# A change to a kernel

A Trainium2 kernel in raw Bass. Each change is traced through the code before it is run; then its result is given, and at the end why.

## The kernel

This version passes the check below. Parts that the changes do not touch are left out, as marked.

~~~python
import concourse.bass as bass
from concourse import mybir
from contextlib import ExitStack
def gnn_stack_kernel(
    nc, x, src, dst, edge_attr, W0, root, gamma, beta, W_l, W_r, att, bias1,
    gW0, gb0, gW1, gb1, gW2, gb2, W3, b3, out,
):
    fp32 = mybir.dt.float32
    bf16 = mybir.dt.bfloat16
    i32 = mybir.dt.int32
    ALU = mybir.AluOpType
    ACT = mybir.ActivationFunctionType
    AX = mybir.AxisListType.X
    P = 128
    N, F = x.shape
    E = src.shape[0]
    D = edge_attr.shape[1]
    KS = W0.shape[0]
    T = (N + P - 1) // P
    TF = N // P
    NR = N - TF * P
    J = 4
    S = 8
    SD = 4
    GE = J * P
    NG = -(-E // (GE * S)) * S
    IT = NG // S
    NB = -(-NG * J // P)
    CH = NB * P
# ... lines 30 to 35 left out
    BIG = 1.0e30
# ... lines 37 to 41 left out
    dst_rows = nc.dram_tensor("dst_rows", (CH * P,), fp32).ap()
    bounds_dram = nc.dram_tensor("bounds_dram", (NB * P // J * 2,), i32).ap()
    ctx = ExitStack()
    with ctx:
        def sb(name, shape, dt=fp32):
            return ctx.enter_context(nc.sbuf_tensor(name, shape, dt))
        def pb(name, cols):
            return ctx.enter_context(nc.psum_tensor(name, [P, cols], fp32))
        def sem(name):
            return ctx.enter_context(nc.semaphore(name))
        X = sb("X", [P, T * F])
        H = sb("H", [P, T * F])
        A = sb("A", [P, T * F])
        R = sb("R", [P, T * F])
        Q = sb("Q", [P, T * 3 * F], bf16)
        Xv, Hv, Av, Rv = (a[:, :].rearrange("p (t f) -> p t f", f=F) for a in (X, H, A, R))
        Qv = Q[:, :].rearrange("p (t s f) -> p t s f", s=3, f=F)
        srci = sb("srci", [P, CH], i32)
        dstf = sb("dstf", [P, CH])
        idx_ring = sb("idx_ring", [P, S * J], i32)
        gath = sb("gath", [P, S * J * P])
        bounds = sb("bounds", [1, NB * P // J * 2], i32)
        gath_spline = gath[:, :].rearrange("p (s j c) -> p s j c", s=S, j=J)[:, :, :, 0:F]
        gath_gat = gath[:, :].rearrange("p (s j c) -> p s j c", s=S, j=J)
        gath_sum = gath[:, :].bitcast(bf16).rearrange("p (s j c) -> p s j c", s=S, j=J)[:, :, :, 0:3 * F]
        ident = sb("ident", [P, P])
        ones = sb("ones", [P, P])
        iota_row = sb("iota_row", [P, P])
        tile_base = sb("tile_base", [P, T])
        node_no = sb("node_no", [P, T])
# ... lines 72 to 74 left out
        w_spline = sb("w_spline", [P, KS // 2 * F])
# ... lines 76 to 82 left out
        att_mat = sb("att_mat", [P, P])
        stage = sb("stage", [P, TG * P])
        hT = sb("hT", [P, TG * P])
        cnt = sb("cnt", [P, T])
        rdeg = sb("rdeg", [P, T])
        dinv = sb("dinv", [P, T])
        mx = sb("mx", [P, T])
        den = sb("den", [P, T])
# ... lines 91 to 97 stand in the diff
        raw_dst = A[:, 0:NB * P].bitcast(i32).rearrange("p (b e) -> p b e", b=NB)
        raw_src = A[:, NB * P:2 * NB * P].bitcast(i32).rearrange("p (b e) -> p b e", b=NB)
        rawf_dst = A[:, 2 * NB * P:3 * NB * P].rearrange("p (b e) -> p b e", b=NB)
        raw_att = R[:, 0:NB * P * D].rearrange("p (b e) -> p b e", b=NB)
# ... lines 102 to 123 stand in the diff
        raw_clear = sem("raw_clear")
        pool_const = sem("pool_const")
        pool_step = sem("pool_step")
        rows_float = sem("rows_float")
        rows_stored = sem("rows_stored")
# ... lines 129 to 132 left out
        bounds_loaded = sem("bounds_loaded")
        link_sem = sem("link_sem")
        node_act = sem("node_act")
        node_vec = sem("node_vec")
        layer_in = sem("layer_in")
# ... lines 138 to 145 stand in the diff
        bn_sum = sem("bn_sum")
        table_rows = sem("table_rows")
        table_ready = sem("table_ready")
        staged = sem("staged")
        prod_t = sem("prod_t")
# ... lines 151 to 154 left out
        idx_ready = [sem(f"idx_ready{s}") for s in range(S)]
        gathered = [sem(f"gathered{s}") for s in range(S)]
        slot_free = [sem(f"slot_free{s}") for s in range(S)]
        bc_ready = [sem(f"bc_ready{s}") for s in range(SD)]
        bc_free = [sem(f"bc_free{s}") for s in range(SD)]
# ... lines 160 to 181 stand in the diff
        block = ctx.enter_context(nc.Block())
        SPLINE, GAT, GCN, SAGE = 0, 1, 2, 5
        G_ROOT, G_GAT, G_GCN, G_SAGE = 0, NT, 2 * NT, 5 * NT
        def vec(k, cols=F):
            return vecs[:, k * F:k * F + cols]
        def over_tiles(ap):
            return ap.unsqueeze(1).to_broadcast([P, T, F])
        def over_features(ap):
            return ap.unsqueeze(2).to_broadcast([P, T, F])
        def wait_apart(eng, register, semaphore, target):
            eng.reg_mov(register, target)
            eng.wait_ge(loaded_edges, 16 * 9)
            eng.wait_ge(semaphore, register)
        def group_bounds(eng, i, regs):
            eng.load(regs, bounds[0:1, bass.ds(i * 2 * S, 2 * S)])
        def tiles(eng, regs, s):
# ... lines 198 to 203 stand in the diff
            for raw, lst in ((raw_dst, dst), (raw_src, src)):
                full = EB * P * P
                sp.dma_start(raw[:, 0:EB, :], lst[0:full].rearrange("(b r e) -> r b e", b=EB, r=P)).then_inc(loaded_edges, 16)
                sp.dma_start(raw[0:ER, EB, :], lst[full:full + ER * P].rearrange("(r e) -> r e", e=P)).then_inc(loaded_edges, 16)
                sp.dma_start(raw[ER:ER + 1, EB, 0:EL], lst[full + ER * P:E].rearrange("(r e) -> r e", r=1)).then_inc(loaded_edges, 16)
            ea = edge_attr.rearrange("e d -> (e d)")
            full = EB * P * P * D
            sp.dma_start(raw_att[:, 0:EB, :], ea[0:full].rearrange("(b r e) -> r b e", b=EB, r=P)).then_inc(loaded_edges, 16)
            sp.dma_start(raw_att[0:ER, EB, :], ea[full:full + ER * P * D].rearrange("(r e) -> r e", r=ER)).then_inc(loaded_edges, 16)
            sp.dma_start(raw_att[ER:ER + 1, EB, 0:EL * D], ea[full + ER * P * D:E * D].rearrange("(r e) -> r e", r=1)).then_inc(loaded_edges, 16)
            sp.dma_start(Xv[:, 0:TF, :], x[0:TF * P, :].rearrange("(t p) f -> p t f", p=P)).then_inc(loaded_nodes, 16)
            sp.dma_start(Xv[0:NR, TF, :], x[TF * P:N, :]).then_inc(loaded_nodes, 16)
            sp.wait_ge(rows_float, 1)
            sp.dma_start(dst_rows.rearrange("(b r e) -> r b e", b=NB, r=P), rawf_dst).then_inc(rows_stored, 16)
            sp.wait_ge(bounds_ready, 1)
# ... lines 219 to 228 stand in the diff
                            sp.wait_ge(bc_free[s % SD], i * (S // SD) + (s // SD + 1))
                            row = dst_rows[bass.ds(i * (S * GE) + s * GE, GE)]
                            sp.dma_start(dst_bc[:, s % SD, :],
# ... lines 232 to 253 stand in the diff
            sp.wait_ge(stored, 32)
        @block.gpsimd
        def _(pool):
            nc.gpsimd.memset(ident[:, :], 0.0).then_inc(pool_step, 1)
            nc.gpsimd.memset(ones[:, :], 1.0).then_inc(pool_step, 1)
            nc.gpsimd.iota(iota_row[:, :], [[1, P]], base=0, channel_multiplier=0,
                           allow_small_or_imprecise_dtypes=True).then_inc(pool_step, 1)
            nc.gpsimd.iota(tile_base[:, :], [[P, T]], base=0, channel_multiplier=0,
                           allow_small_or_imprecise_dtypes=True).then_inc(pool_step, 1)
            nc.gpsimd.iota(node_no[:, :], [[P, T]], base=0, channel_multiplier=1,
                           allow_small_or_imprecise_dtypes=True).then_inc(pool_step, 1)
            pool.wait_ge(pool_step, 5)
            nc.gpsimd.affine_select(out=ident[:, :], in_=ident[:, :], compare_op=ALU.not_equal, fill=1.0,
                                    base=0, pattern=[[-1, P]], channel_multiplier=1).then_inc(pool_const, 1)
            pool_count = pool.alloc_register("pool_count")
            def edge_pass(table, dest, done, tables_stored):
                wait_apart(pool, pool_count, table_ready, tables_stored)
                with pool.Fori(0, IT) as i:
                    for s in range(S):
                        wait_apart(pool, pool_count, idx_ready[s], (i + done + 1) * 16)
                        for j in range(J):
                            nc.gpsimd.indirect_dma_start(
                                out=dest[:, s, j, :], out_offset=None, in_=table,
                                in_offset=bass.IndirectOffsetOnAxis(ap=idx_ring[:, s * J + j:s * J + j + 1], axis=0),
                            ).then_inc(gathered[s], 16)
# ... lines 279 to 284 left out
        def _(act):
# ... lines 286 to 307 left out
            def stage_tiles(parts, first):
                K = sum(p.shape[2] for p in parts)
                to = stage[:, 0:TG * K].rearrange("p (t k) -> p t k", k=K)
                with act.Fori(0, NT) as i:
                    act.wait_ge(prod_t, i + (first + 1))
                    at = 0
                    for part in parts:
                        k = part.shape[2]
                        nc.scalar.activation(to[:, :, at:at + k], part[:, bass.ds(i * TG, TG), :], ACT.Copy).then_inc(staged, 1)
                        at += k
            regs = [act.alloc_register(f"act_bound{k}") for k in range(2 * S)]
            visit = act.alloc_register("act_visit")
# ... lines 320 to 332 stand in the diff
            node_step(bn[:, 3 * F:4 * F], bn[:, 3 * F:4 * F], ACT.Sqrt)
            node_step(H[:, :], H[:, :], ACT.Exp)
            layernorm_steps()
# ... lines 336 to 355 stand in the diff
                stage_tiles([Hv], layer * NT + G_GCN)
                act.wait_ge(split_ask, layer * 2 + 1)
                nc.scalar.activation(Qv[:, :, 0, :], Rv, ACT.Copy).then_inc(split_done, 1)
                act.wait_ge(split_ask, layer * 2 + 2)
                nc.scalar.activation(Qv[:, :, 1, :], Hv, ACT.Copy).then_inc(split_done, 1)
            layernorm_steps()
            node_step(Hv, Qv[:, :, 0, :], ACT.Copy)
            node_step(Rv, Qv[:, :, 1, :], ACT.Copy)
            act.wait_ge(layer_in, 6)
            stage_tiles([Av, Hv], G_SAGE)
        @block.tensor
        def _(pe):
# ... lines 368 to 372 left out
            for n, (rows, k) in enumerate(jobs):
                if n >= 2:
                    pe.wait_ge(set_e, n - 1)
                nc.tensor.transpose(psA[:, (n % 2) * 512:(n % 2) * 512 + P], rows, ident[:, :]).then_inc(set_t, 1)
            nc.tensor.transpose(psB[0:NB, 0:P], cmm[:, 0:NB], ident[:, :]).then_inc(set_t, 1)
            nc.tensor.transpose(psB[0:NB, 512:512 + P], cmm[:, NB:2 * NB], ident[:, :]).then_inc(set_t, 1)
            pe.wait_ge(loaded_params, 16 * 18)
            nc.tensor.transpose(psC[:, 0:F], w3_raw[:, :], ident[0:F, 0:F]).then_inc(set_t, 1)
            pe_count = pe.alloc_register("pe_count")
            def product(K, w, NW, first, parts=1, staged_before=None):
                with pe.Fori(0, NT) as i:
                    wait_apart(pe, pe_count, staged, i * parts + (staged_before + parts))
                    for k in range(TG):
                        ins = nc.tensor.transpose(psA[0:K, k * P:(k + 1) * P], stage[:, k * K:(k + 1) * K], ident[:, :])
                    ins.then_inc(prod_t, 1)
                    pe.wait_ge(prod_te, i + (first + 1))
                    for k in range(TG):
                        ins = nc.tensor.matmul(psB[:, k * NW:(k + 1) * NW], hT[0:K, k * P:(k + 1) * P], w, start=True, stop=True)
                    ins.then_inc(prod_m, 1)
            regs = [pe.alloc_register(f"pe_bound{k}") for k in range(2 * S)]
# ... lines 393 to 446 stand in the diff
                    group_bounds(pe, i, regs)
                    for s in range(S):
                        pe.wait_ge(gathered[s], (i + done + 1) * (16 * J))
                        with tiles(pe, regs, s):
                            pe.reg_add(visit, visit, 1)
                            pe.wait_ge(oh16_ready, visit)
                            for j in range(J):
                                for part in range(3):
                                    ins = nc.tensor.matmul(psD[:, 0:F], oh16v[:, j, :], gath_sum[:, s, j, part * F:(part + 1) * F],
                                                           start=(j == 0 and part == 0), stop=(j == J - 1 and part == 2))
                            ins.then_inc(sum16_ready, 1)
            with pe.Fori(0, 3) as layer:
                wait_apart(pe, pe_count, w_ready, layer + 1)
                with pe.Fori(0, NT) as i:
                    wait_apart(pe, pe_count, staged, layer * NT + i + (2 * NT + 1))
                    for k in range(TG):
                        ins = nc.tensor.transpose(psA[0:F, k * P:(k + 1) * P], stage[:, k * F:(k + 1) * F], ident[:, :])
                    ins.then_inc(prod_t, 1)
                    pe.wait_ge(prod_te, layer * NT + i + (G_GCN + 1))
                    for k in range(TG):
                        ins = nc.tensor.matmul(psB[:, k * F:(k + 1) * F], hT[0:F, k * P:(k + 1) * P], w_cur[:, :], start=True, stop=True)
                    ins.then_inc(prod_m, 1)
# ... lines 469 to 472 left out
        def _(dve):
            chain = [0]
            def link(ins):
                chain[0] += 1
                ins.then_inc(link_sem, 1)
                dve.wait_ge(link_sem, chain[0])
# ... lines 479 to 483 left out
            dve.wait_ge(loaded_edges, 16 * 9)
# ... lines 485 to 490 left out
            for n in range((2 + D) * NB):
# ... lines 492 to 495 left out
                if n < NB:
                    V.tensor_copy(dstf[:, at], ps).then_inc(set_e, 1)
# ... lines 498 to 503 left out
            link(V.tensor_scalar(hat[:, :, :, 0], hat[:, :, :, 1], -1.0, 1.0, ALU.mult, ALU.add))
# ... lines 505 to 507 left out
            V.tensor_reduce(bf[:, :, 0], psB[0:NB, 0:P].rearrange("b (g j) -> b g j", j=J), AX, ALU.min)
            link(V.tensor_reduce(bf[:, :, 1], psB[0:NB, 512:512 + P].rearrange("b (g j) -> b g j", j=J), AX, ALU.max))
            link(V.tensor_scalar(bf[:, :, 0], bf[:, :, 0], float(T * P - 1), None, ALU.min))
            link(V.tensor_tensor(bf[:, :, 1], bf[:, :, 1], bf[:, :, 0], ALU.max))
            link(V.tensor_copy(bnd_i[:, :], bnd_f[:, :]))
            link(V.tensor_scalar(bnd_i[:, :], bnd_i[:, :], 7, None, ALU.arith_shift_right))
# ... lines 514 to 519 stand in the diff
            link(V.memset(cnt[:, :], 0.0))
            for semaphore in slot_free + bc_free + [prod_t]:
                V.engine_nop().then_inc(semaphore, 1)
            asked = [0]
            def ask_act(ins):
                asked[0] += 1
                ins.then_inc(node_vec, 1)
                dve.wait_ge(node_act, asked[0])
            def layernorm_relu():
                link(V.tensor_reduce(s1[:, :], Xv, AX, ALU.add))
                link(V.tensor_scalar(s1[:, :], s1[:, :], 1.0 / F, None, ALU.mult))
                ask_act(V.tensor_tensor(Rv, Xv, over_features(s1[:, :]), ALU.subtract))
                link(V.tensor_reduce(s2[:, :], Hv, AX, ALU.add))
                ask_act(V.tensor_scalar(s2[:, :], s2[:, :], 1.0 / F, EPS, ALU.mult, ALU.add))
                link(V.reciprocal(s2[:, :], s2[:, :]))
                return V.scalar_tensor_tensor(Hv, Rv, 0.0, over_features(s2[:, :]), ALU.max, ALU.mult)
            regs = [dve.alloc_register(f"dve_bound{k}") for k in range(2 * S)]
            visit = dve.alloc_register("dve_visit")
            dve.reg_mov(visit, 0)
            def free_slot(s):
                V.engine_nop().then_inc(slot_free[s], 1)
            dve.wait_ge(loaded_nodes, 32)
            layernorm_relu().then_inc(table_rows, 1)
# ... lines 543 to 548 stand in the diff
                    col = i * (S * J) + s * J
                    h3 = hat[:, bass.ds(col, J), :, :]
                    V.tensor_tensor(hat2, h3[:, :, 1, :].unsqueeze(3).to_broadcast([P, J, 2, 2]),
                                    h3[:, :, 0, :].unsqueeze(2).to_broadcast([P, J, 2, 2]), ALU.mult).then_inc(hat2_ready, 1)
                    dve.wait_ge(hat2_ready, i * S + (s + 1))
                    V.tensor_tensor(hat8, h3[:, :, 2, :].unsqueeze(3).to_broadcast([P, J, 2, 4]),
                                    hat2.rearrange("p j a b -> p j (a b)").unsqueeze(2).to_broadcast([P, J, 2, 4]),
# ... lines 556 to 574 stand in the diff
                    V.tensor_copy(hT[0:K, :], psA[0:K, 0:TG * P]).then_inc(prod_te, 1)
                    dve.wait_ge(prod_m, i + first + 1)
                    evac(i)
            link(V.engine_nop())
            link(V.tensor_scalar(s1[:, :], cnt[:, :], 1.0, None, ALU.max))
            V.reciprocal(rdeg[:, :], s1[:, :])
            ask_act(V.tensor_scalar(s2[:, :], cnt[:, :], 1.0, None, ALU.add))
            V.reciprocal(dinv[:, :], s2[:, :])
            link(V.engine_nop())
            link(V.tensor_tensor(Av, Av, over_features(rdeg[:, :]), ALU.mult))
            def root_out(i):
                at = Av[:, bass.ds(i * TG, TG), :]
                V.tensor_tensor(at, at, psB[:, 0:TG * F].rearrange("p (t f) -> p t f", f=F), ALU.add)
            product_steps(G_ROOT, F, root_out)
            link(V.engine_nop())
            V.tensor_reduce(bn[:, 0:F], Av.rearrange("p t f -> p f t"), AX, ALU.add).then_inc(bn_ask, 1)
# ... lines 591 to 595 left out
            V.tensor_reduce(bn[:, F:2 * F], Hv.rearrange("p t f -> p f t"), AX, ALU.add).then_inc(bn_ask, 1)
# ... lines 597 to 604 left out
            link(V.scalar_tensor_tensor(A[:, :], A[:, :], 0.0, H[:, :], ALU.max, ALU.add))
            link(V.scalar_tensor_tensor(X[:, :], A[:, :], -1.0, X[:, :], ALU.add, ALU.add))
            layernorm_relu().then_inc(layer_in, 1)
            def gat_out(i):
                ps = psB[:, 0:TG * 2 * F].rearrange("p (t a f) -> p t a f", a=2, f=F)
                V.tensor_copy(Av[:, bass.ds(i * TG, TG), :], ps[:, :, 0, :])
                V.tensor_copy(Rv[:, bass.ds(i * TG, TG), :], ps[:, :, 1, :])
            product_steps(G_GAT, F, gat_out)
            V.engine_nop().then_inc(table_rows, 1)
            link(V.engine_nop())
            link(V.tensor_tensor(H[:, :], A[:, :], R[:, :], ALU.add))
            link(V.scalar_tensor_tensor(H[:, :], H[:, :], SLOPE, H[:, :], ALU.mult, ALU.max))
            link(V.tensor_tensor(Hv, Hv, over_tiles(vec(ATT)), ALU.mult))
# ... lines 618 to 651 stand in the diff
            link(V.tensor_tensor(X[:, :], X[:, :], A[:, :], ALU.add))
            link(V.tensor_tensor(Xv, Xv, over_tiles(vec(B1)), ALU.add))
            layernorm_relu().then_inc(layer_in, 1)
            dve.reg_mov(visit, 0)
            def sum_pass():
                with dve.Fori(0, IT) as i:
                    group_bounds(dve, i, regs)
                    for s in range(S):
                        col = i * (S * J) + s * J
                        with tiles(dve, regs, s) as t:
                            dve.reg_add(visit, visit, 1)
                            V.scalar_tensor_tensor(oh16v, iota_row[:, :].unsqueeze(1).to_broadcast([P, J, P]),
                                                   tile_base[:, bass.ds(t, 1)],
                                                   dstf[:, bass.ds(col, J)].unsqueeze(2).to_broadcast([P, J, P]),
                                                   ALU.add, ALU.is_equal).then_inc(oh16_ready, 1)
                            dve.wait_ge(sum16_ready, visit)
# ... lines 668 to 670 left out
            with dve.Fori(0, 3) as layer:
                count = [0]
                def layer_link(ins):
                    count[0] += 1
                    ins.then_inc(layer_sem, 1)
                    dve.wait_ge(layer_sem, layer * LINKS + count[0])
                V.tensor_copy(w_cur[:, :], w_gcn[:, bass.ds(layer * F, F)]).then_inc(w_ready, 1)
# ... lines 678 to 682 left out
                V.engine_nop().then_inc(split_ask, 1)
                dve.wait_ge(split_done, layer * 2 + 1)
                V.tensor_tensor(Hv, Rv, Qv[:, :, 0, :], ALU.subtract).then_inc(split_ask, 1)
                dve.wait_ge(split_done, layer * 2 + 2)
# ... lines 687 to 699 left out
            V.tensor_tensor(Qv[:, :, 2, :], Rv, Qv[:, :, 1, :], ALU.subtract).then_inc(table_rows, 1)
# ... lines 701 to 704 left out
            V.tensor_tensor(Av, Av, over_features(rdeg[:, :]), ALU.mult).then_inc(layer_in, 1)
# ... lines 706 to 709 left out
            V.engine_nop().then_inc(out_ready, 1)
# ... lines 711 to 728 left out
~~~

## The check

Each version is built for the chip and then run in the instruction-level simulator with its race detector on. The run must end, and the outputs must be finite and agree with the reference within bounds. A version can fail by a data race, a semaphore race, a deadlock, NaN or inf, wrong values, a read of memory that it has not written, or a refusal by the build. The simulator fills memory that was never written with NaN and refuses most reads of bytes that still belong to an earlier tile.

## Change 1, to the kernel above

~~~diff
--- before.py
+++ after.py
@@ -91,7 +91,6 @@
         s1 = sb("s1", [P, T])
         s2 = sb("s2", [P, T])
         bn = sb("bn", [P, 4 * F])
-        small = sb("small", [P, 8])
         cmm = sb("cmm", [P, 2 * NB])
         bnd_f = sb("bnd_f", [NB, 2 * P // J])
         bnd_i = sb("bnd_i", [NB, 2 * P // J], i32)
@@ -102,22 +101,36 @@
         rawf_src = H[:, 0:NB * P].rearrange("p (b e) -> p b e", b=NB)
         wmin = H[:, NB * P:2 * NB * P].rearrange("p (b e) -> p b e", b=NB)
         hat = Q[:, 0:NG * J * D * 4].bitcast(fp32).rearrange("p (c d w) -> p c d w", d=D, w=2)
-        z = R[:, 0:J * KS * F].rearrange("p (j k f) -> p j k f", j=J, k=KS)
-        o = J * KS * F
+        z = R[:, 0:2 * J * KS * F].rearrange("p (w j c) -> p w j c", w=2, j=J)
+        o = 2 * J * KS * F
         oh32 = R[:, o:o + GE].rearrange("p (j n) -> p j n", j=J)
-        zt = R[:, o + GE:o + 2 * GE]
-        hat2 = R[:, o + 2 * GE:o + 2 * GE + 4 * J].rearrange("p (j a b) -> p j a b", a=2, b=2)
-        hat8 = R[:, o + 2 * GE + 4 * J:o + 2 * GE + 12 * J].rearrange("p (j a b) -> p j a b", a=2, b=4)
+        zs = R[:, o + GE:o + 2 * GE]
+        zt = R[:, o + 2 * GE:o + 3 * GE]
+        o += 3 * GE
+        hat2 = R[:, o:o + 4 * J].rearrange("p (j a b) -> p j a b", a=2, b=2)
+        hat8 = R[:, o + 4 * J:o + 12 * J].rearrange("p (j a b) -> p j a b", a=2, b=4)
         Q32 = Q[:, :].bitcast(fp32)
         dst_bc = Q32[:, 0:SD * GE].rearrange("p (s e) -> p s e", s=SD)
-        oT, neg, sT, em, pr, prT = (Q32[:, (SD + k) * GE:(SD + k + 1) * GE] for k in range(6))
-        xr_t = Q32[:, (SD + 6) * GE:(SD + 6) * GE + P].rearrange("p (a f) -> p a f", a=2)
+        o = SD * GE
+        oT = Q32[:, o:o + 4 * GE]
+        neg = Q32[:, o + 4 * GE:o + 5 * GE]
+        sT = Q32[:, o + 5 * GE:o + 7 * GE]
+        o += 7 * GE
+        em, pr, prT = (Q32[:, o + k * GE:o + (k + 1) * GE] for k in range(3))
+        xr_t = Q32[:, o + 3 * GE:o + 3 * GE + P].rearrange("p (a f) -> p a f", a=2)
+        floor = sb("floor", [P, 1])
+        neg_max = sb("neg_max", [P, 1])
+        diff = sb("diff", [P, 1])
+        gmax = sb("gmax", [P, 1])
+        decay = sb("decay", [P, 4])
+        row_sum = sb("row_sum", [P, 4])
         oh16 = sb("oh16", [P, GE], bf16)
         oh16v = oh16[:, :].rearrange("p (j n) -> p j n", j=J)
         psA = pb("psA", 1024)
         psB = pb("psB", 1024)
         psC = pb("psC", 512)
         psD = pb("psD", 512)
+        psE = pb("psE", 512)
         loaded_edges = sem("loaded_edges")
         loaded_nodes = sem("loaded_nodes")
         loaded_params = sem("loaded_params")
@@ -138,8 +151,6 @@
         layer_sem = sem("layer_sem")
         split_ask = sem("split_ask")
         split_done = sem("split_done")
-        mask_ready = sem("mask_ready")
-        att_sum = sem("att_sum")
         oh16_ready = sem("oh16_ready")
         sum16_ready = sem("sum16_ready")
         bn_ask = sem("bn_ask")
@@ -160,22 +171,29 @@
         hat2_ready = sem("hat2_ready")
         hat8_ready = sem("hat8_ready")
         z_ready = sem("z_ready")
+        oh_ready = [sem(f"oh_ready{j}") for j in range(J)]
+        oh_used = [sem(f"oh_used{j}") for j in range(J)]
+        zs_ready = sem("zs_ready")
+        zsT_ready = sem("zsT_ready")
         zt_ready = sem("zt_ready")
-        zt_moved = sem("zt_moved")
-        oh_ready = sem("oh_ready")
-        sum_ready = sem("sum_ready")
+        spline_sum = sem("spline_sum")
+        spline_added = sem("spline_added")
+        mask_ready = sem("mask_ready")
         xr_ready = sem("xr_ready")
         s_ready = sem("s_ready")
-        relu_ready = sem("relu_ready")
-        copy_ready = sem("copy_ready")
+        sT_ready = sem("sT_ready")
         e_ready = sem("e_ready")
+        neg_ready = sem("neg_ready")
         gmax_ready = sem("gmax_ready")
         new_max = sem("new_max")
         diff_ready = sem("diff_ready")
-        scale_ready = sem("scale_ready")
+        max_kept = sem("max_kept")
         p_ready = sem("p_ready")
         pT_ready = sem("pT_ready")
         pT_moved = sem("pT_moved")
+        att_sum = sem("att_sum")
+        att_added = sem("att_added")
+        visits_init = sem("visits_init")
         layer_done = sem("layer_done")
         out_ready = sem("out_ready")
         stored = sem("stored")
@@ -198,6 +216,21 @@
             lo = eng.snap(regs[2 * s], min_val=0, max_val=T - 1)
             hi = eng.snap(regs[2 * s + 1], min_val=1, max_val=T)
             return eng.Fori(lo, hi)
+        def registers(eng, name, n):
+            regs = [eng.alloc_register(f"{name}{k}") for k in range(n)]
+            for r in regs:
+                eng.reg_mov(r, 0)
+            return regs
+        def shift(eng, regs, value):
+            for k in range(len(regs) - 1, 0, -1):
+                eng.reg_mov(regs[k], regs[k - 1])
+            eng.reg_mov(regs[0], value)
+        def turn(eng, reg, step, size):
+            eng.reg_alu(reg, reg, step, ALU.add)
+            eng.reg_alu(reg, reg, size - 1, ALU.bitwise_and)
+        def ring(eng, reg, width, size):
+            return bass.ds(eng.snap(reg, min_val=0, max_val=size - width), width)
+        LAG = 4
         @block.sync
         def _(sp):
             sp.wait_ge(raw_clear, 1)
@@ -219,10 +252,10 @@
             sp.dma_start(bounds_dram.rearrange("(b g) -> b g", b=NB), bnd_i[:, :]).then_inc(bounds_stored, 16)
             sp.wait_ge(bounds_stored, 16)
             sp.dma_start(bounds[:, :], bounds_dram.rearrange("(a g) -> a g", a=1)).then_inc(bounds_loaded, 16)
-            def edge_pass(done, with_dst=False):
+            def edge_pass(done, early, with_dst=False):
                 with sp.Fori(0, IT) as i:
                     for s in range(S):
-                        sp.wait_ge(slot_free[s], i + (done + 1))
+                        sp.wait_ge(slot_free[s], i + (done + 1 + (early if s >= LAG else 0)))
                         sp.dma_start(idx_ring[:, s * J:(s + 1) * J],
                                      srci[:, bass.ds(i * (S * J) + s * J, J)]).then_inc(idx_ready[s], 16)
                         if with_dst:
@@ -232,22 +265,22 @@
                                          row.rearrange("(a e) -> a e", a=1).to_broadcast([P, GE])).then_inc(bc_ready[s % SD], 16)
             sp.wait_ge(table_rows, 1)
             sp.dma_start(spline_tab.rearrange("(t p) f -> p t f", p=P), Hv).then_inc(table_ready, 16)
-            edge_pass(SPLINE * IT)
+            edge_pass(SPLINE * IT, 1)
             sp.wait_ge(table_rows, 2)
             rows = gat_tab.rearrange("(t p) (a f) -> p t a f", p=P, a=2)
             for a in range(2):
                 sp.dma_start(rows[:, :, a, :], Av).then_inc(table_ready, 16)
             sp.wait_ge(rows_stored, 16)
-            edge_pass(GAT * IT, with_dst=True)
+            edge_pass(GAT * IT, 2, with_dst=True)
             split_rows = sum_tab.rearrange("(t p) c -> p t c", p=P)
             Qrows = Q[:, :].rearrange("p (t c) -> p t c", t=T)
             with sp.Fori(0, 3) as layer:
                 sp.wait_ge(table_rows, layer + 3)
                 sp.dma_start(split_rows, Qrows).then_inc(table_ready, 16)
-                edge_pass(layer * IT + GCN * IT)
+                edge_pass(layer * IT + GCN * IT, 2)
             sp.wait_ge(table_rows, 6)
             sp.dma_start(split_rows, Qrows).then_inc(table_ready, 16)
-            edge_pass(SAGE * IT)
+            edge_pass(SAGE * IT, 2)
             sp.wait_ge(out_ready, 1)
             sp.dma_start(out[0:TF * P, :].rearrange("(t p) f -> p t f", p=P), Xv[:, 0:TF, :]).then_inc(stored, 16)
             sp.dma_start(out[TF * P:N, :], Xv[0:NR, TF, :]).then_inc(stored, 16)
@@ -320,13 +353,23 @@
             act.reg_mov(visit, 0)
             layernorm_steps()
             act.wait_ge(bounds_loaded, 16)
+            psum_at = act.alloc_register("act_psum_at")
+            act.reg_mov(psum_at, 0)
+            def spline_visit():
+                act.reg_add(visit, visit, 1)
+                old = ring(act, psum_at, GE, 2 * GE)
+                act.wait_ge(oh_used[J - 1], visit)
+                nc.scalar.activation(zs, psA[:, old], ACT.Copy).then_inc(zs_ready, 1)
+                act.wait_ge(zsT_ready, visit)
+                nc.scalar.activation(zt, psB[:, 0:GE], ACT.Copy).then_inc(zt_ready, 1)
+                turn(act, psum_at, GE, 2 * GE)
             with act.Fori(0, IT) as i:
                 group_bounds(act, i, regs)
                 for s in range(S):
                     with tiles(act, regs, s):
-                        act.reg_add(visit, visit, 1)
-                        act.wait_ge(zt_ready, visit)
-                        nc.scalar.activation(zt, psA[:, 0:GE], ACT.Copy).then_inc(zt_moved, 1)
+                        spline_visit()
+            with act.Fori(0, 2):
+                spline_visit()
             node_step(s2[:, :], s2[:, :], ACT.Sqrt)
             stage_tiles([Hv], G_ROOT)
             node_step(A[:, :], H[:, :], ACT.Square)
@@ -336,20 +379,31 @@
             act.wait_ge(layer_in, 1)
             stage_tiles([Hv], G_GAT)
             act.reg_mov(visit, 0)
+            old_at = act.alloc_register("act_old_at")
+            col = act.alloc_register("act_col")
+            act.reg_mov(old_at, 0)
+            act.reg_mov(col, 3)
+            def gat_visit(t):
+                act.reg_add(visit, visit, 1)
+                act.wait_ge(mask_ready, visit)
+                act.wait_ge(s_ready, visit)
+                nc.scalar.activation(xr_t, Rv[:, bass.ds(t, 1), :].to_broadcast([P, 2, F]), ACT.Copy).then_inc(xr_ready, 1)
+                act.wait_ge(pT_ready, visit)
+                nc.scalar.activation(prT, psC[:, 0:GE], ACT.Copy).then_inc(pT_moved, 1)
+                act.wait_ge(diff_ready, visit)
+                c = ring(act, col, 1, 4)
+                nc.scalar.activation(decay[:, c], diff[:, :], ACT.Exp)
+                nc.scalar.activation(pr, em, ACT.Exp, bias=neg_max[:, :], accum_out=row_sum[:, c]).then_inc(p_ready, 1)
+                nc.scalar.activation(neg, oT[:, ring(act, old_at, GE, 4 * GE)], ACT.Copy, bias=-BIG, scale=BIG).then_inc(neg_ready, 1)
+                turn(act, old_at, GE, 4 * GE)
+                turn(act, col, 1, 4)
             with act.Fori(0, IT) as i:
                 group_bounds(act, i, regs)
                 for s in range(S):
                     with tiles(act, regs, s) as t:
-                        act.reg_add(visit, visit, 1)
-                        act.wait_ge(mask_ready, visit)
-                        nc.scalar.activation(xr_t, Rv[:, bass.ds(t, 1), :].to_broadcast([P, 2, F]), ACT.Copy).then_inc(xr_ready, 1)
-                        act.wait_ge(s_ready, visit)
-                        nc.scalar.activation(sT[0:F, :], psA[0:F, 0:GE], ACT.Relu).then_inc(relu_ready, 1)
-                        act.wait_ge(diff_ready, visit)
-                        nc.scalar.activation(small[:, 3:4], small[:, 2:3], ACT.Exp).then_inc(scale_ready, 1)
-                        nc.scalar.activation(pr, em, ACT.Exp, bias=small[:, 1:2], accum_out=small[:, 4:5]).then_inc(p_ready, 1)
-                        act.wait_ge(pT_ready, visit)
-                        nc.scalar.activation(prT, psC[:, 0:GE], ACT.Copy).then_inc(pT_moved, 1)
+                        gat_visit(t)
+            with act.Fori(0, LAG) as t:
+                gat_visit(t)
             layernorm_steps()
             with act.Fori(0, 3) as layer:
                 act.wait_ge(layer_in, layer + 2)
@@ -393,54 +447,97 @@
             visit = pe.alloc_register("pe_visit")
             pe.reg_mov(visit, 0)
             pe.wait_ge(bounds_loaded, 16)
+            psum_at, sum_at, cnt_at = (pe.alloc_register(f"pe_{n}") for n in ("psum_at", "sum_at", "cnt_at"))
+            pe.reg_mov(psum_at, GE)
+            pe.reg_mov(sum_at, 0)
+            pe.reg_mov(cnt_at, 1)
+            def spline_visit(w):
+                pe.reg_add(visit, visit, 1)
+                new = ring(pe, psum_at, GE, 2 * GE)
+                count = ring(pe, cnt_at, 1, 4)
+                done = ring(pe, sum_at, F, 2 * F)
+                for j in range(J):
+                    pe.wait_ge(oh_ready[j], visit)
+                    nc.tensor.matmul(psA[:, new], oh32[:, j, :], z[:, w, j, :], start=(j == 0), stop=(j == J - 1))
+                    nc.tensor.matmul(psE[:, count], oh32[:, j, :], ones[:, 0:1], start=(j == 0),
+                                     stop=(j == J - 1)).then_inc(oh_used[j], 1)
+                    if j == 0:
+                        pe.wait_ge(zs_ready, visit)
+                        for k in range(KS // 2):
+                            ins = nc.tensor.transpose(psB[:, k * P:(k + 1) * P], zs[:, k * P:(k + 1) * P], ident[:, :])
+                        ins.then_inc(zsT_ready, 1)
+                    if j == 1:
+                        pe.wait_ge(zt_ready, visit)
+                        for k in range(KS // 2):
+                            ins = nc.tensor.matmul(psD[:, done], zt[:, k * P:(k + 1) * P], w_spline[:, k * F:(k + 1) * F],
+                                                   start=(k == 0), stop=(k == KS // 2 - 1))
+                        ins.then_inc(spline_sum, 1)
+                turn(pe, psum_at, GE, 2 * GE)
+                turn(pe, cnt_at, 1, 4)
+                turn(pe, sum_at, F, 2 * F)
+            pe.wait_ge(visits_init, 1)
             with pe.Fori(0, IT) as i:
                 group_bounds(pe, i, regs)
                 for s in range(S):
                     pe.wait_ge(z_ready, i * S + (s + 1))
                     with tiles(pe, regs, s):
-                        pe.reg_add(visit, visit, 1)
-                        pe.wait_ge(oh_ready, visit)
-                        for k in range(KS // 2):
-                            for j in range(J):
-                                ins = nc.tensor.matmul(psA[:, k * P:(k + 1) * P], z[:, j, 2 * k:2 * k + 2, :].rearrange("p a f -> p (a f)"),
-                                                       oh32[:, j, :], start=(j == 0), stop=(j == J - 1))
-                        ins.then_inc(zt_ready, 1)
-                        for j in range(J):
-                            nc.tensor.matmul(psC[:, 0:1], oh32[:, j, :], ones[:, 0:1], start=(j == 0), stop=(j == J - 1))
-                        pe.wait_ge(zt_moved, visit)
-                        for k in range(KS // 2):
-                            ins = nc.tensor.matmul(psD[:, 0:F], zt[:, k * P:(k + 1) * P], w_spline[:, k * F:(k + 1) * F],
-                                                   start=(k == 0), stop=(k == KS // 2 - 1))
-                        ins.then_inc(sum_ready, 1)
+                        spline_visit(s % 2)
+            with pe.Fori(0, 2):
+                spline_visit(0)
             product(F, w_root[:, :], F, G_ROOT, staged_before=0)
             for n in range(2):
                 pe.wait_ge(bn_ask, n + 1)
                 nc.tensor.matmul(psC[:, 0:F], ones[:, :], bn[:, n * F:(n + 1) * F], start=True, stop=True).then_inc(bn_sum, 1)
             product(F, w_gat[:, :], 2 * F, G_GAT, staged_before=NT)
             pe.reg_mov(visit, 0)
+            next_visit = pe.alloc_register("pe_next_visit")
+            pair_at = pe.alloc_register("pe_pair_at")
+            old_at = pe.alloc_register("pe_old_at")
+            onehot_at = pe.alloc_register("pe_onehot_at")
+            pe.reg_mov(pair_at, GE)
+            pe.reg_mov(old_at, 0)
+            pe.reg_mov(onehot_at, GE)
+            slots = registers(pe, "pe_slot", LAG)
+            def gat_visit(s):
+                pe.reg_add(visit, visit, 1)
+                pe.reg_add(next_visit, visit, 1)
+                shift(pe, slots, s * J * P)
+                pair = ring(pe, pair_at, GE, 2 * GE)
+                pe.wait_ge(xr_ready, visit)
+                pe.wait_ge(sT_ready, visit)
+                nc.tensor.matmul(psA[:, pair], xr_t.rearrange("p a f -> p (a f)"), oT[:, ring(pe, onehot_at, GE, 4 * GE)], start=True, stop=False)
+                for j in range(J):
+                    o = pe.snap(pair_at, min_val=0, max_val=GE)
+                    ins = nc.tensor.matmul(psA[:, bass.ds(o + j * P, P)], gath_gat[:, s, j, :], ident[:, :],
+                                           start=False, stop=(j == J - 1))
+                ins.then_inc(s_ready, 1)
+                pe.wait_ge(p_ready, visit)
+                for j in range(J):
+                    ins = nc.tensor.transpose(psC[:, j * P:(j + 1) * P], pr[:, j * P:(j + 1) * P], ident[:, :])
+                ins.then_inc(pT_ready, 1)
+                pe.wait_ge(sT_ready, next_visit)
+                pe.wait_ge(gmax_ready, visit)
+                nc.tensor.matmul(psB[:, 0:GE], att_mat[:, :], sT[:, ring(pe, old_at, GE, 2 * GE)],
+                                 start=True, stop=True).then_inc(e_ready, 1)
+                pe.wait_ge(pT_moved, visit)
+                pe.wait_ge(att_added, visit)
+                for j in range(J):
+                    o = pe.snap(slots[3], min_val=0, max_val=(S - 1) * J * P)
+                    ins = nc.tensor.matmul(psD[:, 0:F], prT[:, j * P:(j + 1) * P], gath[:, bass.ds(o + j * P, F)],
+                                           start=(j == 0), stop=(j == J - 1))
+                ins.then_inc(att_sum, 1)
+                turn(pe, pair_at, GE, 2 * GE)
+                turn(pe, old_at, GE, 2 * GE)
+                turn(pe, onehot_at, GE, 4 * GE)
+            pe.wait_ge(visits_init, 2)
             with pe.Fori(0, IT) as i:
                 group_bounds(pe, i, regs)
                 for s in range(S):
                     pe.wait_ge(gathered[s], (i + (GAT * IT + 1)) * (16 * J))
                     with tiles(pe, regs, s):
-                        pe.reg_add(visit, visit, 1)
-                        pe.wait_ge(xr_ready, visit)
-                        nc.tensor.matmul(psA[:, 0:GE], xr_t.rearrange("p a f -> p (a f)"), oT, start=True, stop=False)
-                        for j in range(J):
-                            ins = nc.tensor.matmul(psA[:, j * P:(j + 1) * P], gath_gat[:, s, j, :], ident[:, :], start=False, stop=(j == J - 1))
-                        ins.then_inc(s_ready, 1)
-                        pe.wait_ge(relu_ready, visit)
-                        pe.wait_ge(copy_ready, visit)
-                        nc.tensor.matmul(psB[:, 0:GE], att_mat[:, :], sT, start=True, stop=True).then_inc(e_ready, 1)
-                        pe.wait_ge(p_ready, visit)
-                        for j in range(J):
-                            ins = nc.tensor.transpose(psC[:, j * P:(j + 1) * P], pr[:, j * P:(j + 1) * P], ident[:, :])
-                        ins.then_inc(pT_ready, 1)
-                        pe.wait_ge(pT_moved, visit)
-                        for j in range(J):
-                            ins = nc.tensor.matmul(psD[:, 0:F], prT[:, j * P:(j + 1) * P], gath_gat[:, s, j, 0:F],
-                                                   start=(j == 0), stop=(j == J - 1))
-                        ins.then_inc(att_sum, 1)
+                        gat_visit(s)
+            with pe.Fori(0, LAG):
+                gat_visit(0)
             pe.reg_mov(visit, 0)
             def sum_pass(done):
                 with pe.Fori(0, IT) as i:
@@ -514,6 +611,8 @@
             V.tensor_scalar(bi[:, :, 1], bi[:, :, 1], 1, None, ALU.add).then_inc(bounds_ready, 1)
             dve.wait_ge(set_t, (2 + D) * NB + 3)
             V.tensor_copy(w3[:, :], psC[:, 0:F])
+            V.memset(floor[0:F, :], 0.0)
+            V.memset(floor[F:P, :], -3.0e38)
             V.tensor_scalar(att_mat[0:F, :], att_col[0:F, 0:1].to_broadcast([F, P]), 1.0 - SLOPE, None, ALU.mult)
             V.tensor_scalar(att_mat[F:P, :], att_col[F:P, 0:1].to_broadcast([F, P]), SLOPE, None, ALU.mult)
             V.tensor_scalar(pad_mask[:, :], node_no[:, T - 1:T], float(N), None, ALU.is_lt)
@@ -543,6 +642,34 @@
             dve.wait_ge(rows_stored, 16)
             link(V.memset(A[:, :], 0.0))
             dve.wait_ge(bounds_loaded, 16)
+            for a in (psA, psD, psE):
+                V.memset(a[:, :], 0.0)
+            for semaphore in oh_used + [spline_sum]:
+                V.engine_nop().then_inc(semaphore, 1)
+            V.engine_nop().then_inc(visits_init, 1)
+            then = registers(dve, "dve_tile", 5)
+            sum_at, cnt_at = (dve.alloc_register(f"dve_{n}") for n in ("sum_at", "cnt_at"))
+            dve.reg_mov(sum_at, F)
+            dve.reg_mov(cnt_at, 3)
+            def spline_visit(t, chunk_col):
+                dve.reg_add(visit, visit, 1)
+                shift(dve, then, t)
+                for j in range(J):
+                    dve.wait_ge(oh_used[j], visit)
+                    if chunk_col is None:
+                        V.memset(oh32[:, j, :], 0.0).then_inc(oh_ready[j], 1)
+                    else:
+                        V.tensor_scalar(oh32[:, j, :], iota_row[:, :], tile_base[:, bass.ds(t, 1)],
+                                        dstf[:, bass.ds(chunk_col + j, 1)], ALU.add, ALU.is_equal).then_inc(oh_ready[j], 1)
+                dve.wait_ge(spline_sum, visit)
+                u = dve.snap(then[2], min_val=0, max_val=T - 1)
+                o_t, c_t = Av[:, bass.ds(u, 1), :], cnt[:, bass.ds(u, 1)]
+                V.tensor_tensor(o_t, o_t, psD[:, ring(dve, sum_at, F, 2 * F)].unsqueeze(1), ALU.add).then_inc(spline_added, 1)
+                V.tensor_tensor(c_t, c_t, psE[:, ring(dve, cnt_at, 1, 4)], ALU.add)
+                turn(dve, sum_at, F, 2 * F)
+                turn(dve, cnt_at, 1, 4)
+            def give_back(s):
+                free_slot((s - LAG) % S)
             with dve.Fori(0, IT) as i:
                 group_bounds(dve, i, regs)
                 for s in range(S):
@@ -556,19 +683,17 @@
                                     ALU.mult).then_inc(hat8_ready, 1)
                     dve.wait_ge(hat8_ready, i * S + (s + 1))
                     dve.wait_ge(gathered[s], (i + 1) * (16 * J))
-                    V.tensor_tensor(z, gath_spline[:, s, :, :].unsqueeze(2).to_broadcast([P, J, KS, F]),
+                    V.tensor_tensor(z[:, s % 2, :, :].rearrange("p j (k f) -> p j k f", f=F),
+                                    gath_spline[:, s, :, :].unsqueeze(2).to_broadcast([P, J, KS, F]),
                                     hat8.rearrange("p j a b -> p j (a b)").unsqueeze(3).to_broadcast([P, J, KS, F]),
                                     ALU.mult).then_inc(z_ready, 1)
                     with tiles(dve, regs, s) as t:
-                        dve.reg_add(visit, visit, 1)
-                        V.scalar_tensor_tensor(oh32, iota_row[:, :].unsqueeze(1).to_broadcast([P, J, P]),
-                                               tile_base[:, bass.ds(t, 1)],
-                                               dstf[:, bass.ds(col, J)].unsqueeze(2).to_broadcast([P, J, P]),
-                                               ALU.add, ALU.is_equal).then_inc(oh_ready, 1)
-                        dve.wait_ge(sum_ready, visit)
-                        V.tensor_tensor(Av[:, bass.ds(t, 1), :], Av[:, bass.ds(t, 1), :], psD[:, 0:F].unsqueeze(1), ALU.add)
-                        V.tensor_tensor(cnt[:, bass.ds(t, 1)], cnt[:, bass.ds(t, 1)], psC[:, 0:1], ALU.add)
-                    free_slot(s)
+                        spline_visit(t, col)
+                    give_back(s)
+            with dve.Fori(0, 2) as t:
+                spline_visit(t, None)
+            for s in range(LAG):
+                give_back(s)
             def product_steps(first, K, evac):
                 with dve.Fori(0, NT) as i:
                     dve.wait_ge(prod_t, i + (first + 2))
@@ -618,34 +743,67 @@
             V.memset(den[:, :], 1.0)
             link(V.tensor_reduce(mx[:, :], Hv, AX, ALU.add))
             dve.wait_ge(table_ready, 48)
+            V.memset(neg, -BIG)
+            for a in (psA, psB, psD):
+                V.memset(a[:, :], 0.0)
+            V.memset(pr, 0.0)
+            V.memset(decay[:, :], 1.0)
+            V.memset(row_sum[:, :], 0.0)
+            V.memset(oT, 0.0)
+            for semaphore in (s_ready, sT_ready, e_ready, p_ready, neg_ready, att_sum):
+                V.engine_nop().then_inc(semaphore, 1)
+            V.engine_nop().then_inc(visits_init, 1)
+            link(V.engine_nop())
             dve.reg_mov(visit, 0)
+            for r in then:
+                dve.reg_mov(r, 0)
+            onehot_at, old_at, col4 = (dve.alloc_register(f"dve_{n}") for n in ("onehot_at", "old_at", "col4"))
+            dve.reg_mov(onehot_at, GE)
+            dve.reg_mov(old_at, 0)
+            dve.reg_mov(col4, 1)
+            def gat_visit(t, row):
+                dve.reg_add(visit, visit, 1)
+                shift(dve, then, t)
+                onehot, old = ring(dve, onehot_at, GE, 4 * GE), ring(dve, old_at, GE, 2 * GE)
+                if row is None:
+                    V.tensor_scalar(oT[:, onehot], dst_bc[:, 0, :], -2.0, None, ALU.is_equal).then_inc(mask_ready, 1)
+                else:
+                    V.tensor_scalar(oT[:, onehot], row, node_no[:, bass.ds(t, 1)], None, ALU.is_equal).then_inc(mask_ready, 1)
+                dve.wait_ge(s_ready, visit)
+                V.tensor_scalar(sT[:, old], psA[:, old], floor[:, 0:1], None, ALU.max).then_inc(sT_ready, 1)
+                dve.wait_ge(neg_ready, visit)
+                dve.wait_ge(loaded_edges, 16 * 9)
+                dve.wait_ge(e_ready, visit)
+                V.tensor_tensor_reduce(out=em, in0=psB[:, 0:GE], in1=neg, scale=1.0,
+                                       scalar=-3.0e38, op0=ALU.add, op1=ALU.max, accum_out=gmax[:, :]).then_inc(gmax_ready, 1)
+                dve.wait_ge(gmax_ready, visit)
+                m_t = mx[:, bass.ds(dve.snap(then[2], min_val=0, max_val=T - 1), 1)]
+                V.tensor_scalar(neg_max[:, :], gmax[:, :], m_t, -1.0, ALU.max, ALU.mult).then_inc(new_max, 1)
+                dve.wait_ge(new_max, visit)
+                V.tensor_tensor(diff[:, :], m_t, neg_max[:, :], ALU.add).then_inc(diff_ready, 1)
+                dve.wait_ge(att_sum, visit)
+                u = dve.snap(then[4], min_val=0, max_val=T - 1)
+                c = ring(dve, col4, 1, 4)
+                l_t, o_t = den[:, bass.ds(u, 1)], Av[:, bass.ds(u, 1), :]
+                V.scalar_tensor_tensor(l_t, l_t, decay[:, c], row_sum[:, c], ALU.mult, ALU.add)
+                V.scalar_tensor_tensor(o_t, o_t, decay[:, c], psD[:, 0:F].unsqueeze(1), ALU.mult, ALU.add).then_inc(att_added, 1)
+                dve.wait_ge(diff_ready, visit)
+                V.tensor_scalar(m_t, neg_max[:, :], -1.0, None, ALU.mult).then_inc(max_kept, 1)
+                turn(dve, onehot_at, GE, 4 * GE)
+                turn(dve, old_at, GE, 2 * GE)
+                turn(dve, col4, 1, 4)
             with dve.Fori(0, IT) as i:
                 group_bounds(dve, i, regs)
                 for s in range(S):
                     dve.wait_ge(bc_ready[s % SD], (i * (S // SD) + (s // SD + 1)) * 16)
-                    row = dst_bc[:, s % SD, :]
                     with tiles(dve, regs, s) as t:
-                        dve.reg_add(visit, visit, 1)
-                        node = node_no[:, bass.ds(t, 1)]
-                        V.tensor_scalar(neg, row, node, -BIG, ALU.not_equal, ALU.mult)
-                        V.tensor_scalar(oT, row, node, None, ALU.is_equal).then_inc(mask_ready, 1)
-                        dve.wait_ge(s_ready, visit)
-                        V.tensor_copy(sT[F:P, :], psA[F:P, 0:GE]).then_inc(copy_ready, 1)
-                        dve.wait_ge(loaded_edges, 16 * 9)
-                        dve.wait_ge(e_ready, visit)
-                        V.tensor_tensor_reduce(out=em, in0=psB[:, 0:GE], in1=neg, scale=1.0, scalar=-3.0e38,
-                                               op0=ALU.add, op1=ALU.max, accum_out=small[:, 0:1]).then_inc(gmax_ready, 1)
-                        dve.wait_ge(gmax_ready, visit)
-                        m_t, l_t, o_t = mx[:, bass.ds(t, 1)], den[:, bass.ds(t, 1)], Av[:, bass.ds(t, 1), :]
-                        V.tensor_scalar(small[:, 1:2], small[:, 0:1], m_t, -1.0, ALU.max, ALU.mult).then_inc(new_max, 1)
-                        dve.wait_ge(new_max, visit)
-                        V.tensor_tensor(small[:, 2:3], m_t, small[:, 1:2], ALU.add).then_inc(diff_ready, 1)
-                        dve.wait_ge(att_sum, visit)
-                        V.tensor_scalar(m_t, small[:, 1:2], -1.0, None, ALU.mult)
-                        V.scalar_tensor_tensor(l_t, l_t, small[:, 3:4], small[:, 4:5], ALU.mult, ALU.add)
-                        V.scalar_tensor_tensor(o_t, o_t, small[:, 3:4], psD[:, 0:F].unsqueeze(1), ALU.mult, ALU.add)
+                        gat_visit(t, dst_bc[:, s % SD, :])
                     V.engine_nop().then_inc(bc_free[s % SD], 1)
-                    free_slot(s)
+                    give_back(s)
+            with dve.Fori(0, LAG) as t:
+                gat_visit(t, None)
+            for s in range(LAG):
+                give_back(s)
             link(V.engine_nop())
             link(V.reciprocal(s1[:, :], den[:, :]))
             link(V.tensor_tensor(Av, Av, over_features(s1[:, :]), ALU.mult))
~~~

### Trace

1. The hunks, in order.
- `small` goes. `z` doubles into two halves, `zs` joins `oh32` and `zt` in R, and Q32 is recarved (`oT` 4×GE, `sT` 2×GE). `floor`, `neg_max`, `diff`, `gmax`, `decay`, `row_sum` and `psE` appear.
- Semaphores: `oh_ready[j]`, `oh_used[j]`, `zs_ready`, `zsT_ready`, `spline_sum`, `spline_added`, `neg_ready`, `max_kept`, `att_added`, `visits_init` and others.
- Helpers `registers`, `shift`, `turn`, `ring`, with `LAG = 4`.
- Sync: `early` is added to the `slot_free` target for s >= 4.
- ACT, PE and DVE: the spline visit becomes a pipeline drained by 2 extra visits, the GAT visit one drained by 4.
- DVE: slots are returned four groups late by `give_back`.

2. Space. PSUM is psA 2 banks, psB 2, psC 1, psD 1, psE 1: 7 of 8. New SBUF tensors hold 48 bytes per partition against 32 removed. With F=64 and KS=8, R is used up to 4096 + 1536 + 48 = 5680 columns, and Q32 up to 2048 + 3584 + 1536 + 128 = 7296. The value of N is left out, so the fit inside T*F and T*3*F/2 cannot be formed. No verdict rests on it.

3. Slots. Does `early` balance? Slot 4 starts at 1. DVE at i=0, s=0 calls `give_back(0)`, giving slot 4 the value 2, and sync waits for 0+1+1 = 2. At i=1, s=0 it becomes 3, the target 3. Slot 0 is returned at s=4: value 2, target 2 at i=1. After the pass slots 4..7 get one more: IT+2. In GAT the i=0 target is IT+3, met by the s=0 return. Balanced.

4. GAT alignment. DVE visit v writes one-hot slot v%4, and PE visit v scores into psA half v%2. DVE visit v+1 floors that half into `sT`, and PE visit v+1 forms `e` from it after `sT_ready` v+2. DVE visit v+2 reduces with `then[2]`, ACT v+2 writes `pr`, and PE v+3 transposes and multiplies with `slots[3]`, the slot of v. DVE v+4 adds with `then[4]`. Decay column: ACT visit a writes (a+2)%4, DVE visit a+2 reads (a+2)%4. All agree, and four drain visits suffice.

5. GAT hazards. psD: PE v waits `att_added` >= v, and DVE v waits `att_sum` >= v, which PE v-1 supplies above the initial 1; no cycle. psB: PE v waits `gmax_ready` >= v before writing. psC: `pT_moved` v-1 precedes the transposes of v. psA: writer and reader use different banks. `em` and `neg_max`: DVE v waits `neg_ready` >= v, so ACT v-1 has finished. The `m_t` write is followed next visit by a wait on that visit's own later `gmax_ready`, which covers it. A slot returned after DVE visit v was last used by PE visit v-1 at the latest, covered by `att_sum` >= v.

6. GAT first trips: psA, psB, psD, `pr`, `decay`, `row_sum`, `neg` and `oT` are preset before `visits_init` 2. psC is written by PE before ACT reads it. Masked rows give exp of about -1e30, which is 0. Nothing uninitialised appears.

7. Spline, ACT and PE. PE visit 1 writes psA[512:1024], while ACT visit 1 reads the preset psA[0:512]. ACT v waits `oh_used[J - 1]` >= v, hence PE v-1 is done. PE v overwrites the half ACT v-1 read, after `zs_ready` v-1. psB and `zt` are ordered by `zt_ready` and `zsT_ready`. A `z` half is rewritten after a visit of the group between, whose `oh_used` wait covers the older readers. These close, with separate banks.

8. Spline, psE columns. PE visit v writes column v%4. DVE visit v starts at 3, so it reads column (v+2)%4, that of visit v-2, matching `then[2]`. psD: PE v-1 wrote half v%2 times F, which DVE v reads. Addresses are right. Reuse of a half at PE v+1 waits `oh_ready[1]` v+1, issued after DVE's add on a FIFO engine.

9. Are psD and psE accesses apart by bank? DVE visit v first releases all four `oh_ready[j]` to v, then passes `dve.wait_ge(spline_sum, visit)`, which PE visit v-1 met at its j==1. It then reads `psD[:, ring(dve, sum_at, F, 2 * F)]` and `psE[:, ring(dve, cnt_at, 1, 4)]`. PE visit v is meanwhile free to run j=0..3, each writing `psE[:, count]`, and at j==1 `psD[:, done]`. Both halves of psD, and all four columns of psE, lie in one 2 KiB bank each. The Trainium skill's PSUM page says accesses by two engines to one bank and quadrant collide even at disjoint columns. No PE wait names `spline_added`, unlike `att_added` in GAT. Nothing separates them, and the N=512 fp32 matmuls of visit v are running just when DVE reads.

10. Are DVE's own updates ordered? Visit v does `V.tensor_tensor(o_t, o_t, psD...)` on `Av[u]`, incrementing `spline_added`, which nobody waits for, then `c_t`. At visit v+1 DVE waits `oh_used[j]` >= v+1 and `spline_sum` >= v+1, both from PE visit v, which needed from DVE nothing later than the `oh_ready` of visit v, issued before that add. So neither wait implies that the add finished.

11. Can u repeat without a group boundary between? Across a boundary the `hat2_ready` wait covers the add. Take one-visit groups with t=5 at visits 8 and 9, then a group with t=5,6 at visits 10 and 11. Then u at visits 10 and 11 is t(8), t(9) = 5, 5, both inside one group. The drain also has two successive visits with no group work between, and visits 1 and 2 both have u=0. The same cells of Av and `cnt` are read after an unawaited write on the same engine. The Trainium skill's VectorE page says DRAIN does not make a same-engine read-after-write safe, though one intervening DVE op removed the measured stale read; here four stand between, so silicon values may survive. By ordering alone the pair has no semaphore edge, where GAT has one, and even `dve.wait_ge(diff_ready, visit)` before rewriting `m_t`.

12. Remaining places. Preset increments of `oh_used` and `spline_sum` come before `visits_init`, which PE waits for, so none of these semaphores mixes unordered increments. `Copy` with immediate `bias=-BIG, scale=BIG` gives 0 or -1e30. The two drain visits memset `oh32` to 0, so stray sums are zero.

13. Weighing. Counts, lags, slots and start values hold, so deadlock and wrong values look unlikely. The weak place is the spline pass, met before GAT: DVE reads of psD/psE share banks with unheld PE writes (step 9), and repeated Av/`cnt` updates lack a wait (steps 10 and 11). The forecast is a race report in the spline pass. The doubt is whether the detector counts disjoint columns of one bank, or same-queue pairs with instructions between.

Verdict before the run: it fails with a data race (chance of passing: 36 in 100).

### Result

The version failed with a data race.

~~~text
PsumBankConflict: PSUM bank conflict (core 0): PE WRITE(psE) and the earlier DVE READ(psE) both use PSUM bank 6, partitions 0-31, and nothing orders them: the earlier instruction is DVE instruction #129 and engine PE is only synchronized with DVE instructions through #124.
Prior Instruction I-4637 : DVE TensorTensor out=[dt.float32@cnt_set:R[DVE_tmp_4640][[98, 128], [1, 1]]] in=[dt.float32@cnt_set:R[DVE_tmp_4640][[98, 128], [1, 1]], dt.float32@psE_set:R[DVE_tmp_4644][[512, 128], [1, 1]]] op=AluOpType.add 
Current Instruction I-2026 :  PE Matmult out=[dt.float32@psE_set:R[PE_tmp_2024][[512, 128], [1, 1]]] in=[dt.float32@ones_set:[[128, 128], [1, 1]], dt.float32@R_set+4096:[[6272, 128], [1, 128]]] start_tensor_calc=True stop_tensor_calc=False tile_size=(128, 128) tile_position=(0, 0)  update:S[oh_used0]++1
~~~

## Trying a fix

Step 9 found this: `R_set+4096` is `oh32` at j=0, so PE I-2026 is the first `psE` write of a visit. DVE #129 is that visit's `cnt` add, and `oh_ready[0]` orders PE only through #124. `spline_added` must cover both adds and be awaited.

~~~diff
--- before.py
+++ after.py
@@ -460,4 +460,6 @@
                     pe.wait_ge(oh_ready[j], visit)
                     nc.tensor.matmul(psA[:, new], oh32[:, j, :], z[:, w, j, :], start=(j == 0), stop=(j == J - 1))
+                    if j == 0:
+                        pe.wait_ge(spline_added, visit)
                     nc.tensor.matmul(psE[:, count], oh32[:, j, :], ones[:, 0:1], start=(j == 0),
                                      stop=(j == J - 1)).then_inc(oh_used[j], 1)
@@ -665,6 +667,6 @@
                 u = dve.snap(then[2], min_val=0, max_val=T - 1)
                 o_t, c_t = Av[:, bass.ds(u, 1), :], cnt[:, bass.ds(u, 1)]
-                V.tensor_tensor(o_t, o_t, psD[:, ring(dve, sum_at, F, 2 * F)].unsqueeze(1), ALU.add).then_inc(spline_added, 1)
-                V.tensor_tensor(c_t, c_t, psE[:, ring(dve, cnt_at, 1, 4)], ALU.add)
+                V.tensor_tensor(o_t, o_t, psD[:, ring(dve, sum_at, F, 2 * F)].unsqueeze(1), ALU.add)
+                V.tensor_tensor(c_t, c_t, psE[:, ring(dve, cnt_at, 1, 4)], ALU.add).then_inc(spline_added, 1)
                 turn(dve, sum_at, F, 2 * F)
                 turn(dve, cnt_at, 1, 4)
~~~

DVE visit v adds after PE visit v-1 only, so the PE wait for `spline_added` >= v closes no cycle. It precedes every `psE` and `psD` write of visit v. The next visit's `oh_used` then also orders the repeated `Av` and `cnt` updates. Counts start at 0 and match. The GAT pass already has its own waits by bank; a fault there, hidden so far, is the remaining risk. Chance of passing: 82 in 100.

The patched version failed with a data race.

~~~text
RaceCondition: Single-core race (core 0)
WRITE(R) without proper synchronization with prior op READ(R) which is Activation instruction #3490, but this WRITE is only synchronized with Activation instructions through #3489.
Prior Instruction I-1732 : ACT Activation out=[dt.float32@Q_set+7168:[[9408, 128], [1, 128]]] in=[dt.float32@R_set:R[Activation_tmp_1730][[6272, 128], [0, 2], [1, 64]], 0, 1, 0] func=ActivationFunctionType.Copy  update:S[xr_ready]++1
Current Instruction I-6499 : DVE TensorTensor wait:S[link_sem]>=45 out=[dt.float32@R_set:[[6272, 128], [1, 6272]]] in=[dt.float32@X_set:[[6272, 128], [1, 6272]], dt.float32@s1_set:[[98, 128], [1, 98], [0, 64]]] op=AluOpType.subtract  update:S[node_vec]++1
~~~

### A second try, on top of the first

The first fault is gone, and one it hid now shows. ACT #3490 is an `xr_t` copy, which reads `Rv`; the DVE write is `layernorm_relu`'s subtract into `Rv`, after the GAT pass. Let V be the last drain visit. DVE visit V waits for `neg_ready` >= V and `att_sum` >= V. With their initial 1, these counts come from ACT and PE visit V-1, so DVE can leave while ACT visit V still reads `Rv`. The added lag set this off. DVE needs a wait for `neg_ready` V+1, raised by ACT's last instruction of visit V. `att_sum` V+1 does the same for PE, whose last visit still reads `oT`, `sT`, `pr` and `prT` in Q. The spline drain needs nothing: the `node_act` wait on `s2` covers ACT and `prod_m` covers PE before R is rewritten.

~~~diff
--- before.py
+++ after.py
@@ -805,4 +805,7 @@
             with dve.Fori(0, LAG) as t:
                 gat_visit(t, None)
+            dve.reg_add(visit, visit, 1)
+            dve.wait_ge(neg_ready, visit)
+            dve.wait_ge(att_sum, visit)
             for s in range(LAG):
                 give_back(s)
~~~

Each semaphore starts at 1 and gains one per visit, so V+1 is reached exactly. ACT visit V needs only `diff_ready` V and PE's `pT_ready` V; PE visit V needs `sT_ready` V+1 and `att_added` V, all supplied by DVE visit V. No cycle follows. `visit` is set to 0 again before the sum passes. The remaining risk is a further hidden fault in the later passes, which the change touches only through the slot counts. Chance of passing: 85 in 100.

The patched version passed the check.

The runs confirm the `psE` and `Rv` orders; no chip run was made. The patch cures both. The `psE` wait also holds PE's later matmuls of the visit behind all four one-hots and both adds, giving up that overlap. No message asked for the `att_sum` wait, and no run tested it alone. "ACT visit V needs only `diff_ready` V and PE's `pT_ready` V" is false: it also waits for `mask_ready` and `s_ready`. That `node_act` covers ACT after the spline drain rests on `node_step`, whose lines are left out.

## Why change 1 failed

The deciding rule is in the message and on the Trainium skill's PSUM page: two engines may not touch one bank and quadrant unordered, disjoint columns included. A chip is exposed too: the page reports an error for such a collision, and wrong data in much of a colliding read, less when the read is small. The removed code had PE's count matmul write `psC` ahead of `sum_ready`, and PE's next one waited for a later `oh_ready`.

The second fault has another rule. Where a semaphore is preset to 1, a wait for the visit number counts only through the other engine's previous visit. Inside the loop the next visit makes up the difference; after the drain there is no next visit, so what reuses the buffers needs a wait for one more, or another wait that covers the last visit, as the try finds for the spline drain. Before the change DVE waited for `att_sum` from PE's same visit, and PE had by then waited for `pT_moved`, which ACT raised last in that visit, after its read of `Rv`.

The trace in hindsight. The forecast was right, and step 9 decided it. One number is false, in step 11: "here four stand between". Between the `Av` add of one visit and that of the next stand the `cnt` add and four one-hots, and between the two `cnt` adds stand four one-hots and the `Av` add: five each time. The result settles the doubt of step 13 about disjoint columns of one bank: they count. It leaves open whether the detector would have reported the same-engine updates of steps 10 and 11. The patched version closes that gap: PE waits for `spline_added` before it raises the `oh_used` that DVE's next visit awaits. The trace missed the second fault: step 5 checks the GAT hazards from visit to visit, and no step follows the last drain visit into `layernorm_relu`.

To carry over. When a change pipelines PE writes against another engine's reads of PSUM, place each ring slot by its 2 KiB bank and its quadrants, not its column, and find the wait that orders the read before the next write to that bank and quadrant. Then check the exit: after the last drain visit, find the wait that covers each other engine's last visit.
